# A change to a kernel

A Trainium2 kernel in Tile. Each change is traced through the code before it is run; then its result is given, and at the end why.

## The inputs

From the reference program:

~~~python
kernel_name = 'mk_cond_seq_d2_seqx_r2_ed7e4c'
~~~

The reference program's inputs, by name, type and shape:

~~~text
x: float32 [128, 128, 1024]
itok_B_1_2: int32 [128]
L0_cond_W_down: float32 [3, 1024, 512]
L0_cond_b_down: float32 [3, 512]
L0_cond_W_up: float32 [3, 512, 1024]
L0_cond_b_up: float32 [3, 1024]
L0_cond_gamma: float32 [3, 1024]
L0_cond_beta: float32 [3, 1024]
L1_cond_W_down: float32 [3, 1024, 512]
L1_cond_b_down: float32 [3, 512]
L1_cond_W_up: float32 [3, 512, 1024]
L1_cond_b_up: float32 [3, 1024]
L1_cond_ln_w: float32 [3, 1024]
L1_cond_ln_b: float32 [3, 1024]
~~~

## The kernel

This version passes the check below.

~~~python
import heapq
import itertools
from contextlib import ExitStack
import concourse.bass as bass
import concourse.tile as tile
from concourse import mybir
from concourse.bass import ds, ts
from concourse._compat import with_exitstack
F32 = mybir.dt.float32
I32 = mybir.dt.int32
AF = mybir.ActivationFunctionType
ALU = mybir.AluOpType
ENG = mybir.EngineType
AX = mybir.AxisListType
IN_ORDER = mybir.DependencyInfo(mybir.DependencyClass.NoSync, mybir.DependencyReason.DATA)
P = 128
SQ = 32
NQ = P // SQ
LN_EPS = 1e-05
@with_exitstack
def kernel_body(
    ctx: ExitStack,
    tc: tile.TileContext,
    x: bass.AP,
    itok: bass.AP,
    layers: list,
    out: bass.AP,
):
    nc = tc.nc
    B, S, H = x.shape
    R, _, K = layers[0][0].shape
    assert S == P and B == P and H == 2 * K and R == 3
    NPAIR = (B - R + 1) // 2
    W = H
    FIRST = ["B11", "B21", "T3", "B22", "T1", "T2", "T4"]
    ORDER = ["B11", "B21", "T2", "T1", "T3", "B22", "T4"]
    const = ctx.enter_context(tc.tile_pool(name="const", bufs=1))
    wpool = ctx.enter_context(tc.tile_pool(name="weights", bufs=1))
    work = ctx.enter_context(tc.tile_pool(name="work", bufs=2))
    small = ctx.enter_context(tc.tile_pool(name="small", bufs=3))
    psum = ctx.enter_context(tc.tile_pool(name="psum", bufs=2, space=bass.MemoryType.PSUM))
    dram = ctx.enter_context(tc.tile_pool(name="mid", bufs=1, space=bass.MemoryType.DRAM))
    NI = NPAIR + 1
    hd = [dram.tile([2, S, K], F32, tag=f"hd{n}", name=f"hd{n}") for n in range(NI)]
    mid = [dram.tile([2, S, H], F32, tag=f"mid{n}", name=f"mid{n}") for n in range(NI)]
    scratch = {
        (layer, up): {
            t: dram.tile([P, R, W], F32, tag=f"{t}_{layer}{up}", name=f"{t}_{layer}{up}")
            for t in ("T1", "T2", "T3", "T4")
        }
        for layer in range(2)
        for up in (0, 1)
    }
    def flat(tag, bufs, name, size=2048):
        return work.tile([P, size], F32, tag=tag, name=name, bufs=bufs)
    def block_rows(layer, up, name, q, r):
        w = layers[layer][2 if up else 0]
        rows, cols = w.shape[1] // NQ, w.shape[2] // 2
        k, n = int(name[1]) - 1, int(name[2]) - 1
        src = w[r, ds(q * rows + k * rows // 2, rows // 2), ts(n, cols)]
        return src.rearrange("(j i) c -> i j c", i=SQ)
    def load_block(dst, layer, up, name, roles):
        cols = layers[layer][2 if up else 0].shape[2] // 2
        for q in range(NQ):
            for k, r in enumerate(roles):
                nc.sync.dma_start(
                    dst[ts(q, SQ), k].rearrange("p (j c) -> p j c", c=cols),
                    block_rows(layer, up, name, q, r),
                )
    def weight_tile(name):
        return wpool.tile([P, R, W], F32, tag="w", name=name, bufs=8)
    def table(v, tag):
        t = wpool.tile([P, R, H], F32, tag=tag, name=tag)[:, :, 0 : v.shape[1]]
        nc.scalar.dma_start(t, v.rearrange("(o r) n -> o r n", o=1).to_broadcast((P, R, v.shape[1])))
        return t
    def bias_table(v, tag):
        n = v.shape[1] // 2
        t = table(v, tag)
        nc.vector.tensor_tensor(t[:, :, n:], t[:, :, n:], t[:, :, 0:n], ALU.subtract)
        return t
    def first_weights():
        t = {}
        for name in ("B11", "B21", "B12", "B22"):
            t[name] = weight_tile(name + "_00")
            load_block(t[name], 0, 0, name, range(R))
        return t
    def first_sums(t):
        for name in ("T1", "T2", "T4"):
            t[name] = weight_tile(name + "_00")
        for r in range(R):
            nc.vector.tensor_tensor(t["T1"][:, r], t["B12"][:, r], t["B11"][:, r], ALU.subtract)
            nc.vector.tensor_tensor(t["T2"][:, r], t["B22"][:, r], t["T1"][:, r], ALU.subtract)
        for r in range(R):
            nc.vector.tensor_tensor(t["B12"][:, r], t["B22"][:, r], t["B12"][:, r], ALU.subtract)
            nc.vector.tensor_tensor(t["T4"][:, r], t["B21"][:, r], t["T2"][:, r], ALU.subtract)
        t["T3"] = t.pop("B12")
    def load_later(layer, up, r):
        u = wpool.tile([P, 3, W], F32, tag="bu", name="sums_u")
        v = wpool.tile([P, 3, W], F32, tag="gamma", name="sums_v")
        for k, name in enumerate(("B11", "B12", "B22")):
            load_block(u[:, k : k + 1], layer, up, name, [r])
        load_block(v[:, 0:1], layer, up, "B21", [r])
        return u, v
    def later_sums(layer, up, r, u, v):
        nc.vector.tensor_tensor(v[:, 1], u[:, 1], u[:, 0], ALU.subtract)
        nc.vector.tensor_tensor(v[:, 2], u[:, 2], v[:, 1], ALU.subtract)
        nc.vector.tensor_tensor(u[:, 1], u[:, 2], u[:, 1], ALU.subtract)
        nc.vector.tensor_tensor(v[:, 0], v[:, 0], v[:, 2], ALU.subtract)
        for name, src in (("T1", v[:, 1]), ("T2", v[:, 2]), ("T3", u[:, 1]), ("T4", v[:, 0])):
            nc.sync.dma_start(scratch[layer, up][name][:, r], src)
    def load_weight(t, layer, up, name):
        t[name] = weight_tile(f"{name}_{layer}{up}")
        if name[0] == "B":
            load_block(t[name], layer, up, name, range(R))
        else:
            nc.sync.dma_start(t[name], scratch[layer, up][name])
    area = flat("s", 3, "sorting", 1792)
    used = [0]
    def f32(shape, name):
        n = 1
        for k in shape[1:]:
            n *= k
        piece = area[:, used[0] : used[0] + n]
        used[0] += n
        assert used[0] <= 1152
        if len(shape) == 3:
            piece = piece.rearrange("p (a b) -> p a b", b=shape[2])
        return piece
    def clamped(raw, shape, name):
        low = f32(shape, name)
        nc.vector.tensor_scalar(low, raw, float(-R), float(R - 1), ALU.max, ALU.min)
        wrap = f32(shape, name)
        nc.vector.tensor_scalar(wrap, low, 0.0, float(R), ALU.is_lt, ALU.mult)
        nc.vector.tensor_tensor(low, low, wrap, ALU.add)
        return low
    raw_row = const.tile([P, B], I32, name="raw_row")
    nc.sync.dma_start(raw_row, itok.rearrange("(o b) -> o b", o=1).to_broadcast((P, B)))
    raw_col = const.tile([P, 1], I32, name="raw_col")
    nc.sync.dma_start(raw_col, itok.rearrange("(b o) -> b o", o=1))
    weights = first_weights()
    iota_i = const.tile([P, B], I32, name="iota_i")
    nc.gpsimd.iota(iota_i, [[1, B]], base=0, channel_multiplier=0)
    iota_c = const.tile([P, 1], I32, name="iota_c")
    nc.gpsimd.iota(iota_c, [[0, 1]], base=0, channel_multiplier=1)
    iota_row, iota_col = f32([P, B], "iota_row"), f32([P, 1], "iota_col")
    nc.vector.tensor_copy(iota_row, iota_i)
    nc.vector.tensor_copy(iota_col, iota_c)
    mhalf = const.tile([P, 2], F32, name="mhalf")
    nc.vector.memset(mhalf, -0.5)
    eps = const.tile([P, 1], F32, name="eps")
    nc.vector.memset(eps, LN_EPS)
    role_row = clamped(raw_row, [P, B], "role_row")
    role_col = clamped(raw_col, [P, 1], "role_col")
    eq, lower = f32([P, B], "eq"), f32([P, B], "lower")
    nc.vector.tensor_scalar(eq, role_row, role_col, None, ALU.is_equal)
    nc.vector.tensor_scalar(lower, iota_row, iota_col, None, ALU.is_lt)
    nc.vector.tensor_tensor(lower, lower, eq, ALU.mult)
    rank = f32([P, 1], "rank")
    nc.vector.tensor_reduce(rank, lower, AX.X, ALU.add)
    count = f32([P, R], "count")
    hit = f32([P, B], "hit")
    for r in range(R):
        nc.vector.tensor_scalar(hit, role_row, float(r), None, ALU.is_equal)
        nc.vector.tensor_reduce(count[:, r : r + 1], hit, AX.X, ALU.add)
    count_i = const.tile([P, R], I32, name="count_i")
    nc.vector.tensor_copy(count_i, count)
    odd_i = const.tile([P, R], I32, name="odd_i")
    nc.vector.tensor_scalar(odd_i, count_i, 1, None, ALU.bitwise_and)
    odd, even = f32([P, R], "odd"), f32([P, R], "even")
    nc.vector.tensor_copy(odd, odd_i)
    nc.vector.tensor_tensor(even, count, odd, ALU.subtract)
    own = f32([P, 3], "own")
    nc.vector.memset(own, 0.0)
    pref = f32([P, R, 3], "pref")
    nc.vector.memset(pref, 0.0)
    sel = f32([P, R], "sel")
    for r in range(R):
        nc.vector.tensor_copy(pref[:, r, 0:1], even[:, r : r + 1])
        if r:
            nc.vector.tensor_tensor(
                pref[:, r, 1:2], pref[:, r - 1, 1:2], even[:, r - 1 : r], ALU.add
            )
            nc.vector.tensor_tensor(
                pref[:, r, 2:3], pref[:, r - 1, 2:3], odd[:, r - 1 : r], ALU.add
            )
        nc.vector.tensor_scalar(sel[:, r : r + 1], role_col, float(r), None, ALU.is_equal)
        nc.vector.scalar_tensor_tensor(
            own, pref[:, r], sel[:, r : r + 1], own, ALU.mult, ALU.add
        )
    slot, left, move = f32([P, 1], "slot"), f32([P, 1], "left"), f32([P, 1], "move")
    nc.vector.tensor_tensor(slot, own[:, 1:2], rank, ALU.add)
    nc.vector.tensor_tensor(left, rank, own[:, 0:1], ALU.is_ge)
    nc.vector.scalar_tensor_tensor(
        move, own[:, 2:3], float(B - R + 1), slot, ALU.add, ALU.subtract
    )
    nc.vector.scalar_tensor_tensor(slot, move, left, slot, ALU.mult, ALU.add)
    onehot = f32([P, B], "onehot")
    nc.vector.tensor_scalar(onehot, iota_row, slot, None, ALU.is_equal)
    def gathered(col, name):
        wide = f32([P, SQ], name + "_wide")
        nc.vector.tensor_copy(wide, col.to_broadcast((P, SQ)))
        ps = psum.tile([P, 512], F32, tag="a", name=name + "_ps", bufs=2)
        nc.tensor.matmul(ps[0:SQ, 0:B], wide, onehot, start=True, stop=True)
        t = const.tile([1, B], I32, name=name)
        nc.vector.tensor_copy(t, ps[0:1, 0:B])
        return t
    zero = area[:, 1152:1792]
    nc.gpsimd.memset(zero, 0.0)
    for t in ("b", "e"):
        for k in range(3):
            ps = psum.tile([P, 512], F32, tag=t, name=f"{t}_{k}", bufs=3)
            nc.tensor.matmul(ps, zero[:, 0:P], zero[:, P:640], start=True, stop=True)
    perm = gathered(iota_col, "perm")
    role = gathered(role_col, "role")
    def reg(t, s, engines, top):
        return nc.values_load(
            t[0:1, s : s + 1],
            engines=engines,
            min_val=0,
            max_val=top,
            skip_runtime_bounds_check_because="computed on the chip, always in this range",
        )
    def roles(n, engines):
        if n < NPAIR:
            r = reg(role, 2 * n, engines, R - 1)
            return [r, r]
        return [reg(role, 2 * n + s, engines, R - 1) for s in range(2)]
    def samples(n, engine):
        return [reg(perm, 2 * n + s, [engine], B - 1) for s in range(2)]
    def quartered(t, srcs):
        for s, src in enumerate(srcs):
            n = src.shape[-1] // NQ
            for q in range(NQ):
                nc.sync.dma_start(
                    t[s][ts(q, SQ)], src[:, ts(q, n)].rearrange("(a t) c -> t a c", t=SQ)
                )
    def x_of(layer, n, engine):
        if layer:
            return [mid[n][s] for s in range(2)]
        return [x[ds(i, 1)].rearrange("o s h -> (o s) h") for i in samples(n, engine)]
    def winograd_sums(dst, a):
        half = a.shape[2] // 2
        a11, a12, a21, a22 = (a[:, i, ts(k, half)] for i in range(2) for k in range(2))
        nc.gpsimd.tensor_tensor(dst[:, 1], a11, a21, ALU.subtract)
        nc.gpsimd.tensor_tensor(a21, a21, a22, ALU.add)
        nc.gpsimd.tensor_tensor(dst[:, 0], a21, a11, ALU.subtract)
        nc.gpsimd.tensor_tensor(dst[:, 2], a12, dst[:, 0], ALU.subtract)
    def product(ps, a, w, r, cols, start=False):
        n = a.shape[1]
        for j in range(n):
            nc.tensor.matmul(
                ps[:, 0:cols],
                a[:, j],
                w[:, ds(r, 1), ts(j, cols)],
                start=start and j == 0,
                stop=j == n - 1,
                skip_group_check=True,
            )
    BANKS = {"b": 3, "a": 2, "e": 3}
    def bank(t, tag):
        return psum.tile([P, 512], F32, tag=t, name=f"{t}{tag}", bufs=BANKS[t])
    def seeded(t, tag, bias, r, cols):
        ps = bank(t, tag)
        k = "be".index(t)
        nc.scalar.copy(ps[:, 0:cols], bias[:, ds(r, 1), ts(k, cols)].rearrange("p o n -> p (o n)"))
        return ps
    def item_products(item, cols):
        n, a, w, rr, sums = item.n, item.a, item.w, item.rr, item.sums
        half = a.shape[2] // 2
        A = lambda i, k: a[:, i, ts(k, half)]
        ps = {}
        seed = lambda t, key, r: ps.update({key: seeded(t, item.tag, item.bias, r, cols)})
        if n < NPAIR:
            r = rr[0]
            def s1():
                product(ps["b"], A(0, 0), w["B11"], r, cols)
                item.begin(0, 0, ps["b"])
            def s2():
                ps["a"] = bank("a", item.tag)
                product(ps["a"], A(0, 1), w["B21"], r, cols, True)
                item.end(0, 0, ps["a"])
            def s3():
                product(ps["b"], sums[:, 0], w["T2"], r, cols)
                item.begin(0, 1, ps["b"])
            def s4():
                product(ps["e"], A(1, 0), w["T1"], r, cols)
                item.begin(1, 1, ps["e"])
            def s5():
                product(ps["b"], sums[:, 1], w["T3"], r, cols)
                item.end(1, 1, ps["b"])
            def s6():
                product(ps["e"], sums[:, 2], w["B22"], r, cols)
                item.end(0, 1, ps["e"])
            def s7():
                product(ps["b"], A(1, 1), w["T4"], r, cols)
                item.whole(1, 0, ps["b"])
            steps = [(2 * i, f) for i, f in enumerate((s1, s2, s3, s4, s5, s6, s7))]
            return steps + [(-4, lambda: seed("b", "b", r)), (1.5, lambda: seed("e", "e", r))]
        def left_over(s):
            r = rr[s]
            def t1():
                product(ps[s, "b"], A(s, 0), w["B11"], r, cols)
                item.begin(s, 1, ps[s, "b"])
                product(ps[s, "b"], A(s, 1), w["B21"], r, cols)
                item.whole(s, 0, ps[s, "b"])
            def t2():
                product(ps[s, "e"], A(s, 0), w["T1"], r, cols)
                product(ps[s, "e"], A(s, 1), w["B22"], r, cols)
                item.end(s, 1, ps[s, "e"])
            return [
                (6 * s - 4, lambda: seed("b", (s, "b"), r)),
                (6 * s - 1, lambda: seed("e", (s, "e"), r)),
                (6 * s, t1),
                (6 * s + 3, t2),
            ]
        return left_over(0) + left_over(1)
    class Down:
        LOAD, REST, PREPARE = -11.9, -11.8, -8.8
        def __init__(self, layer, n, w, tables):
            self.layer, self.n, self.w, self.bias = layer, n, w, tables[0]
            self.tag = f"d{layer}_{n}"
        def load(self):
            self.xq = [
                flat("q", 4, f"xq{self.tag}_{s}", H).rearrange("p (a c) -> p a c", a=NQ)
                for s in range(2)
            ]
            quartered(self.xq, x_of(self.layer, self.n, ENG.SP))
        def load_rest(self):
            pass
        def prepare(self):
            self.a = flat("t", 3, "xT" + self.tag).rearrange("p (s j c) -> p s j c", s=2, c=P)
            for s in range(2):
                nc.vector.transpose(
                    self.a[:, s].rearrange("p j (a t) -> p j a t", t=SQ),
                    self.xq[s].rearrange("p a (j i) -> p j a i", i=SQ),
                )
            self.sums = None
            if self.n < NPAIR:
                self.sums = flat("s", 3, "S" + self.tag, 1792)[:, 0:1536].rearrange(
                    "p (m j c) -> p m j c", m=3, c=P
                )
                winograd_sums(self.sums, self.a)
            self.rr = roles(self.n, [ENG.PE, ENG.Activation])
        def products(self):
            return [(0 if self.n < NPAIR else -0.5, self.first)] + item_products(self, K // 2)
        def first(self):
            self.h = flat("h", 2, "h" + self.tag, K * 2).rearrange("p (s n) -> p s n", s=2)
        def part(self, s, k):
            return self.h[:, s, ts(k, K // 2)]
        def begin(self, s, k, ps):
            nc.scalar.copy(self.part(s, k), ps[:, 0 : K // 2])
        def end(self, s, k, ps):
            y = self.part(s, k)
            nc.vector.tensor_tensor(y, ps[:, 0 : K // 2], y, ALU.add)
            nc.scalar.activation(y, y, AF.Gelu)
        def whole(self, s, k, ps):
            nc.scalar.activation(self.part(s, k), ps[:, 0 : K // 2], AF.Gelu)
        def finish(self):
            at = 12.5
            return [(at, lambda: nc.scalar.dma_start(hd[self.n].rearrange("s p n -> p s n"), self.h))]
    class Up:
        LOAD, REST, PREPARE = -11.5, -7, -5.5
        def __init__(self, layer, n, w, tables):
            self.layer, self.n, self.w, self.tables = layer, n, w, tables
            self.bias = tables[0]
            self.tag = f"u{layer}_{n}"
        def load(self):
            self.hq = flat("q", 4, "hq" + self.tag, H).rearrange(
                "p (s a c) -> p s a c", s=2, a=NQ
            )
            quartered([self.hq[:, s] for s in range(2)], [hd[self.n][s] for s in range(2)])
        def load_rest(self):
            self.x = flat("t", 3, "x" + self.tag).rearrange("p (s n) -> p s n", s=2)
            for s, src in enumerate(x_of(self.layer, self.n, ENG.SP)):
                nc.sync.dma_start(self.x[:, s], src)
        def prepare(self):
            both = flat("s", 3, "hT" + self.tag, 1792)
            self.a = both[:, 0:1024].rearrange("p (s j c) -> p s j c", s=2, c=P)
            for s in range(2):
                nc.vector.transpose(
                    self.a[:, s].rearrange("p j (a t) -> p j a t", t=SQ),
                    self.hq[:, s].rearrange("p a (j i) -> p j a i", i=SQ),
                )
            self.sums = None
            if self.n < NPAIR:
                self.sums = both[:, 1024:1792].rearrange("p (m j c) -> p m j c", m=3, c=P)
                winograd_sums(self.sums, self.a)
            self.rr = roles(self.n, [ENG.PE, ENG.DVE, ENG.Pool, ENG.Activation])
            self.stat = small.tile([P, 2, 2], F32, tag="stat", name="stat" + self.tag)
        def products(self):
            return item_products(self, H // 2)
        def part(self, s, k):
            return self.x[:, s, ts(k, H // 2)]
        def begin(self, s, k, ps):
            y = self.part(s, k)
            nc.vector.tensor_tensor(y, ps, y, ALU.add)
        def end(self, s, k, ps):
            y = self.part(s, k)
            nc.vector.scalar_tensor_tensor(
                y, ps, 1.0, y, ALU.mult, ALU.add, accum_out=self.stat[:, s, k : k + 1]
            )
        whole = end
        def finish(self):
            steps = []
            for s in range(2):
                t = (10.4 if self.n < NPAIR else 6 * s + 3.4) if s == 0 else 12.4
                one = lambda n: small.tile([P, 2], F32, tag=n, name=n + self.tag, bufs=6)
                box = {}
                row = lambda k, s=s: self.tables[k][:, ds(self.rr[s], 1), :].rearrange(
                    "p o n -> p (o n)"
                )
                def squares(s=s, box=box, one=one):
                    part, box["m"], box["v"] = one("part"), one("mean"), one("var")
                    nc.scalar.mul(part, self.stat[:, s], -1.0 / H)
                    m, v = box["m"][:, 0:1], box["v"][:, 0:1]
                    nc.scalar.activation(m, part[:, 0:1], AF.Identity, bias=part[:, 1:2])
                    box["o"] = flat("q", 4, f"o{self.tag}_{s}", H)
                    nc.scalar.activation(box["o"], self.x[:, s], AF.Square, bias=m, accum_out=v)
                    nc.scalar.activation(v, v, AF.Identity, bias=eps, scale=1.0 / H)
                    nc.gpsimd.tensor_tensor(v, v, mhalf[:, 0:1], ALU.pow)
                def scaled(s=s, box=box, row=row):
                    nc.vector.scalar_tensor_tensor(
                        box["o"], self.x[:, s], box["m"][:, 0:1], row(1), ALU.add, ALU.mult
                    )
                def stored(s=s, box=box, row=row):
                    o, v = box["o"], box["v"][:, 0:1]
                    if s == 0:
                        nc.scalar.mul(o, o, v)
                        nc.gpsimd.tensor_tensor(o, o, row(2), ALU.add)
                    else:
                        nc.vector.scalar_tensor_tensor(o, o, v, row(2), ALU.mult, ALU.add)
                    if self.layer == 0:
                        dst = mid[self.n][s]
                    else:
                        i = reg(perm, 2 * self.n + s, [ENG.SP], B - 1)
                        dst = out[ds(i, 1)].rearrange("o s h -> (o s) h")
                    nc.sync.dma_start(dst, o)
                steps += [(t, squares), (t + 1.3, scaled), (t + 3.1, stored)]
            return steps
    SLOTS = 7
    events = []
    count_ = itertools.count()
    def at(time, step):
        heapq.heappush(events, (time, next(count_), step))
    bd = [bias_table(layers[0][1], "beta")]
    first_sums(weights)
    state = {(0, 0): (weights, bd)}
    later = [(layer, up, r) for layer, up in ((0, 1), (1, 0), (1, 1)) for r in range(R)]
    phases = [(0, 0), (0, 1), (1, 0), (1, 1)]
    def begin(ph):
        layer, up = ph
        v = layers[layer]
        if up:
            state[ph] = ({}, [bias_table(v[3], "bu"), table(v[4], "gamma")])
        else:
            state[ph] = ({}, [bias_table(v[1], "bu")])
    def move_bias(ph):
        state[ph] = (state[ph][0], [bias_table(layers[ph[0]][1], "beta")])
    def make(ph, n, box):
        layer, up = ph
        box["item"] = (Up if up else Down)(layer, n, *state[ph])
    sequence = list(range(NPAIR // 2)) + [NPAIR] + list(range(NPAIR // 2, NPAIR))
    for k, ph in enumerate(phases):
        for m, n in enumerate(sequence):
            base = SLOTS * (k * NI + m)
            box = {}
            kind = Up if ph[1] else Down
            at(base + kind.LOAD, lambda ph=ph, n=n, box=box: (make(ph, n, box), box["item"].load()))
            at(base + kind.REST, lambda box=box: box["item"].load_rest())
            def go(box=box, base=base):
                item = box["item"]
                item.prepare()
                for time, step in item.products() + item.finish():
                    at(base + time, step)
            at(base + kind.PREPARE, go)
            if ph == (1, 0) and m == NI // 2:
                at(base, lambda: move_bias((1, 0)))
        if k + 1 < len(phases):
            nxt = phases[k + 1]
            at(base - 2 * SLOTS, lambda nxt=nxt: begin(nxt))
            if nxt[1]:
                end = base + 2 * SLOTS - 1
                at(end, lambda nxt=nxt: state[nxt][1].append(table(layers[nxt[0]][5], "beta")))
            names = FIRST if k == 0 else ORDER
            for i, name in enumerate(ORDER):
                free = 2 * ORDER.index(names[i - 1]) if i else -SLOTS
                at(base + free + 0.75, lambda nxt=nxt, name=name: load_weight(state[nxt][0], *nxt, name))
    for i, job in enumerate(later):
        uv = []
        at(SLOTS * (4 + 2 * i) + 0.25, lambda job=job, uv=uv: uv.extend(load_later(*job)))
        at(SLOTS * (5 + 2 * i) + 0.25, lambda job=job, uv=uv: later_sums(*job, *uv))
    issued = {}
    traced = nc.cur_bb.bb.instructions
    while events:
        step = heapq.heappop(events)[2]
        before = len(traced)
        step()
        for i in traced[before:]:
            if str(i.engine).split('.')[-1] not in "PE".split(): continue
            last = issued.get(i.engine)
            if last is not None:
                tc.add_manual_dep(i, last.name, IN_ORDER, reason="order of the steps")
            issued[i.engine] = i
_INS = [
    "x", "itok_B_1_2",
    "L0_cond_W_down", "L0_cond_b_down", "L0_cond_W_up", "L0_cond_b_up", "L0_cond_gamma", "L0_cond_beta",
    "L1_cond_W_down", "L1_cond_b_down", "L1_cond_W_up", "L1_cond_b_up", "L1_cond_ln_w", "L1_cond_ln_b",
]
def kernel(**inputs):
    import numpy as _np
    import concourse.bacc as _bacc
    import concourse.tile as _tile
    from concourse import mybir as _mybir
    from concourse.bass_utils import run_bass_kernel_spmd as _run
    nc = _bacc.Bacc("TRN2", target_bir_lowering=False, num_devices=1)
    arrays, args = {}, []
    for name in _INS:
        a = _np.ascontiguousarray(inputs[name])
        arrays[f"in_{name}_dram"] = a
        args.append(nc.dram_tensor(f"in_{name}_dram", a.shape, _mybir.dt.from_np(a.dtype), kind="ExternalInput").ap())
    shape = inputs["x"].shape
    out = nc.dram_tensor("out_0_dram", shape, F32, kind="ExternalOutput").ap()
    with _tile.TileContext(nc) as tc:
        kernel_body(tc, args[0], args[1], [args[2:8], args[8:14]], out)
    r = _run(nc, [arrays], core_ids=[0])
    return r.results[0]["out_0_dram"]
~~~

## The check

Each version is built for the chip and then run in the instruction-level simulator with its race detector on. The run must end, and the outputs must be finite and agree with the reference within bounds. A version can fail by a data race, a semaphore race, a deadlock, NaN or inf, wrong values, a read of memory that it has not written, or a refusal by the build. The simulator fills memory that was never written with NaN and refuses most reads of bytes that still belong to an earlier tile. Tile gives a tile its slot at its first write; tiles of one tag take their slots in the order in which the code first writes them, while other ready work may be reordered; a deadlock over slots is found when the kernel is built.

## Change 1, to the kernel above

~~~diff
--- before.py
+++ after.py
@@ -496,7 +496,7 @@
         before = len(traced)
         step()
         for i in traced[before:]:
-            if str(i.engine).split('.')[-1] not in "PE".split(): continue
+            if str(i.engine).split('.')[-1] not in "Activation".split(): continue
             last = issued.get(i.engine)
             if last is not None:
                 tc.add_manual_dep(i, last.name, IN_ORDER, reason="order of the steps")
~~~

### Trace

1. The single hunk changes the filter of the event loop. Before, `tc.add_manual_dep(i, last.name, IN_ORDER, ...)` chained the PE instructions in traced order. Now it chains the Activation instructions, its `dma_start` and register loads included, and PE loses its chain. Touched: PSUM tags "a" (2 banks), "b" (3), "e" (3), their written-bits, and tiles `h`, `o`, `part`, `mean`, `var` and the tables. No shape or space changes. The setup code before the loop is chained in neither version.

2. Does the filter select anything? `"Activation".split()` is `["Activation"]`, and the kernel names the engine `ENG.Activation`, so the strings match. Each edge runs from an instruction to an earlier traced one. Data edges also point back in trace order, so these edges alone form no cycle.

3. Written-bits. `product(ps["b"], ...)` has `start=False` and adds onto the bias from `nc.scalar.copy` in `seeded`. The Trainium skill, page "PSUM — Partial Sum Buffer", states that a ScalarE write leaves the bits alone, that a matmul without the first flag adds only where the bit is set, and that a first-flag matmul clears its whole bank. The six zeroing matmuls write all 512 columns of tiles b_0..b_2 and e_0..e_2, which sets those bits.

4. Can freed PE order clear them? In the loop, `start=True` appears only in s2, on tag "a". 2+3+3 = 8 banks, one per slot, so "a" shares no bank with "b" or "e". The zeroing matmuls are the first writes of their tags, so they precede every seed of those tags. Do b_0..b_2 take three different banks? A tile with no reader could release early and its slot be reused. These matmuls precede the loop, and their input `zero` depends on one memset, while the first loop matmul needs weights, transposes and a seed behind them. The removed chain did not govern this placement.

5. Order inside one bank, item d0_0 (base 0). Seed b at -4, s1 at 0 writes, `begin(0,0)` reads, s3 at 4 writes, `begin(0,1)` reads, s5 at 8, `end(1,1)`, s7 at 12, `whole(1,0)`. Each is an access to the same tile, so read-after-write and write-after-read edges hold the sequence without the PE chain. In s2, j=0 carries the start flag and j>0 write the same `ps[:, 0:cols]`: a write-after-write edge on one tile. The PSUM page states that matmuls start and complete in program order, which carries the scheduled order to the bank.

6. Middle trip, the left-over item n=63 (NPAIR = 126//2 = 63, NI = 64, m=31, base 217). Seeds b at base-4 and base+2, e at base-1 and base+5. `t1` runs B11, `begin`, B21, `whole` on one tile, ordered as in step 5. Last trip: k=3, m=63, base 7·255 = 1785, n=62, the same s1..s7.

7. Slot deadlock from the new chain? An Activation instruction that first writes a tile now blocks all later Activation work until a slot is free. It hangs only if the release needs later Activation work. Tag b lives from base-4 to base+12: at time 10, item 2 seeds while items 0 (until 12) and 1 are live, making 3 of 3. At 17, item 0 is done. Around the left-over (base L): seeds at L-18, L-11, L-4, L+2, L+3, with last reads L-2, L+5, L, L+6. At L+3 the live tiles are L-11, L+2 and the new one: 3.

8. Tag e lives from 1.5 to 10: at most 2, and at L+8.5 the left-over's second tile (until L+9) plus the new one. Tag h, bufs 2: first written at base, stored at 12.5, so the write at 14 follows the store of item 0.

9. Tag q, bufs 4, in Up: `hq` lives from -11.5 to -5.5, o0 from 10.4 to 13.5, o1 from 12.4 to 15.5. Modulo 7 these cover 2.5–1.5, 3.4–6.5 and 5.4–1.5: peak 3. At the Up-to-Down border, with b the last Up base: two `xq` from b-4.9 to b-1.8, `hq` until b-5.5. At b-3.6 o0 joins two `xq`; at b-1.6 the `xq` are read. From b+2.1 to b+5.2, two `xq` plus o0 at b+3.4 make 3, and o1 comes at b+5.4. All fit.

10. Tables, bufs 1, loaded on the Activation queue. At `begin(nxt)`, base-14, the earlier holder of "bu" or "gamma" has no reader traced later: `move_bias` at m=32 shifts phase (1,0) to "beta", and items already made seed by base+8.5. The "beta" load at base+13 of the last Down item follows its seed at 1.5. In phase (0,1), `begin((1,0))` at base-14 takes "bu" while the remaining Up items still seed from it, up to base+1.5. With bufs 1 that `nc.scalar.dma_start` needs the slot, whose release needs `seeded` copies traced later on Activation. The new chain puts those copies behind the DMA: the DMA waits for the release, the release for the copies, the copies for the DMA.

11. Weighing. No race or wrong sum follows from dropping the PE chain. The "bu" cycle at time 7·127-14 = 875 holds on every schedule: the seeds of items m=62 and 63 (878, 885) read `state[(0,1)]`'s "bu" tile. Unchained, the scheduler could run them before the load. The build should find this deadlock.

Verdict before the run: it deadlocks (chance of passing: 4 in 100).

### Result

The version deadlocked.

~~~text
DeadlockException: Deadlock detected!
Tile bu_10415 (needed by I-10416, InstDMACopy from kernel.py::74) is waiting for a slot of tag 'bu' (without tag= or offset=, a tile's tag is its name) of pool 'weights' (bufs=1); all of that tag's slots are held by bu_5097.
Tile xu0_62_10492 (needed by I-10499, InstDMACopy from kernel.py::375) is waiting for a slot of tag 't' of pool 'work' (bufs=3); all of that tag's slots are held by xu0_59_10240, xu0_60_10323, xu0_61_10406.
Tile B21_10_10604 (needed by I-10605, InstDMACopy from kernel.py::66) is waiting for a slot of tag 'w' of pool 'weights' (bufs=8); all of that tag's slots are held by B11_01_5181, B11_10_10504, B21_01_5257, B22_01_5336, T1_01_5383, T2_01_5308, T3_01_5406, T4_01_5323.
If the tiles on a line above must be live at the same time, raise bufs= for their tag or give some of them another tag.
  line 523, in kernel: with _tile.TileContext(nc) as tc:
~~~

## Trying a fix

Step 10 found this fault: bu_10415 is the table of `begin((1, 0))`, its I-10416 the chained `nc.scalar.dma_start`, and bu_5097 the holder still to be seeded from. The tag "t" and "w" lines follow from it. The load must leave the Activation chain; one line in `table` suffices.

~~~diff
--- before.py
+++ after.py
@@ -72,5 +72,5 @@
     def table(v, tag):
         t = wpool.tile([P, R, H], F32, tag=tag, name=tag)[:, :, 0 : v.shape[1]]
-        nc.scalar.dma_start(t, v.rearrange("(o r) n -> o r n", o=1).to_broadcast((P, R, v.shape[1])))
+        nc.sync.dma_start(t, v.rearrange("(o r) n -> o r n", o=1).to_broadcast((P, R, v.shape[1])))
         return t
     def bias_table(v, tag):
~~~

The load on the SP queue carries no manual edge, so the seeds at 878 to 890.5 can run, release bu_5097 and let the load follow before the first Down seed at 892. No memory is added. At the last Up border the first `xT` waits for an `x` tile read until 1.5 later, but no Activation step between needs it; "q" then peaks at 4 of 4. A fault hidden in the freed PE order remains the risk. Chance of passing: 86 in 100.

The patched version passed the check.

The run confirms that the cycle is gone and that unchained PE order passes in the simulator; the patched version was not run on a chip. It cures the fault and gives up a part of the change: the loop's table loads leave the Activation chain, though a single one closed the cycle. "The load must leave" is too strong: a load, with its subtraction, traced after the seed at 890.5 and before the one at 892 would not close this cycle either, if `Down`, which takes its table when it is made at 884.1, were given the tile before the load; that was not run. "The seeds at 878 to 890.5" omits the one at 876.5.

## Why change 1 failed

A first write into a full tag must not be ordered ahead of an instruction that the slot's release needs, directly or through another engine; the rule comes from the message's held slot and the edges of `add_manual_dep`. These lines stand in the passing kernel too, where Activation is unchained and Tile can schedule the `seeded` copies before the load.

On a chip. The build stops while the instructions are being ordered, so no program exists and nothing reaches a chip.

The trace in hindsight. Step 10 decided it, by the real cause, and step 11's 875 recounts correctly. One sentence of step 10 is false: at `begin(nxt)` the earlier holder "has no reader traced later". That holds for `begin((0,1))` and `begin((1,1))`, but `begin((1,0))` has five later readers, a case the step itself then finds.

Step 4 rested on a guess: whether b_0..b_2 take three banks was left open. Step 11's "the scheduler could run them before the load" also rested on unseen scheduler behaviour. The patched version has no PE chain, keeps that load at 875 without a chain edge, and passed, which supports both points in the simulator only.

Step 9's "peak 3" is too low. It leaves out the left-over Up item (base L), whose `o0` lives from L+3.4 to L+6.5: at L+5.4 it, `o0` and `o1` of the item at L-7, and the `hq` of the item at L+14 hold 4 of 4, so the tag still fits. Its "at b-1.6 the `xq` are read" is too early as well: the first `xT` needs the slot of an `x` tile whose last reader is traced at b-0.3, so at b-1.6 two `xq`, `o0` and `o1` hold 4 of 4, the peak that the try counts. The trace named no second fault, and the run of the patched version showed none.

To carry over. When a change forces traced order on an engine, list each first write that engine issues into a tag with all slots held, DMAs included. Check whether the release of the slot needs an instruction traced later on the same engine, either as a user of the current holder or as something that a user on another engine waits for.
